# Four-layer transformer with cross attention, local attention and mixture-of-experts stages

A Trainium2 kernel in raw Bass, and a series of changes to it. Each change is traced through the code, then its result is given.

The kernel keeps the token state `x` in SBUF as 16 tiles of 128 rows and passes it through stages for attention, local attention, routing, MoE and dense experts. Each stage gives five engine functions, and the engines are ordered by semaphores wrapped in `Signal`, whose base grows by `total` each time a name is used again. An MoE stage scatters rows to `xs`, runs 23 slot tiles with two alternating buffer sets `u`, stores the results to `ys`, and gathers them into the 16 slots of `y_back` for a weighted add. The local attention loops over 4 batches: TensorE fills PSUM banks with transposes, scores, context and outputs, ScalarE and VectorE read them, and the Tanh of each output is added to `x`.

## The inputs

The reference program's inputs, by name, type and shape:

~~~text
x: float32 [4, 512, 256]
ctx_1024: float32 [4, 64, 256]
condB_tau: float32 [4]
fside_BxS2_0: float32 [4, 64]
condB_pt: float32 [4]
_lenS2: int32 [4]
L0_xcond_Wq: float32 [256, 256]
L0_xcond_bq: float32 [256]
L0_xcond_Wk: float32 [256, 256]
L0_xcond_bk: float32 [256]
L0_xcond_Wv: float32 [256, 256]
L0_xcond_bv: float32 [256]
L0_xcond_Wo: float32 [256, 256]
L0_xcond_bo: float32 [256]
L0_ffn_gate_w: float32 [256, 8]
L0_ffn_w1: float32 [8, 256, 1024]
L0_ffn_w2: float32 [8, 1024, 256]
L1_xcond_Wq: float32 [256, 256]
L1_xcond_bq: float32 [256]
L1_xcond_Wk: float32 [256, 256]
L1_xcond_bk: float32 [256]
L1_xcond_Wv: float32 [256, 256]
L1_xcond_bv: float32 [256]
L1_xcond_Wo: float32 [256, 256]
L1_xcond_bo: float32 [256]
L1_ffn_router_w: float32 [256, 8]
L1_ffn_router_b: float32 [8]
L1_ffn_routed_w1: float32 [8, 256, 128]
L1_ffn_routed_w3: float32 [8, 256, 128]
L1_ffn_routed_w2: float32 [8, 128, 256]
L1_ffn_shared_w1: float32 [2, 256, 128]
L1_ffn_shared_w3: float32 [2, 256, 128]
L1_ffn_shared_w2: float32 [2, 128, 256]
L2_xcond_W_a: float32 [256, 256]
L2_xcond_W_c: float32 [256, 512]
L2_ffn_gate_w: float32 [8, 256]
L2_ffn_gate_b: float32 [8]
L2_ffn_W1: float32 [8, 256, 1024]
L2_ffn_b1: float32 [8, 1024]
L2_ffn_W2: float32 [8, 1024, 256]
L2_ffn_b2: float32 [8, 256]
L3_xcond_Wq: float32 [256, 256]
L3_xcond_bq: float32 [256]
L3_xcond_Wk: float32 [256, 256]
L3_xcond_bk: float32 [256]
L3_xcond_Wv: float32 [256, 256]
L3_xcond_bv: float32 [256]
L3_xcond_Wo: float32 [256, 256]
L3_xcond_bo: float32 [256]
L3_ffn_router_gate: float32 [256, 8]
L3_ffn_gate_w: float32 [8, 256, 1024]
L3_ffn_up_w: float32 [8, 256, 1024]
L3_ffn_down_w: float32 [8, 1024, 256]
~~~

## The kernel

This version passes the check below. Parts that the changes do not touch are left out, as marked.

~~~python
import math
from contextlib import ExitStack
import numpy as np
import concourse.bass as bass
from concourse import mybir
FP32 = mybir.dt.float32
FP32R = mybir.dt.float32r
BF16 = mybir.dt.bfloat16
I32 = mybir.dt.int32
ALU = mybir.AluOpType
ACT = mybir.ActivationFunctionType
AX = mybir.AxisListType
P = 128
B, SEQ, D = 4, 512, 256
T = B * SEQ
TILES = T // P
TPB = SEQ // P
DC = D // P
HEADS, DK = 16, 16
HPC = HEADS // DC
PAIRS = HEADS // 2
KEYS = 64
VW = 2 * DK + 2
E = 8
F = 1024
FC = F // P
FPAIRS = FC // 2
HID = 128
SHARED = 2
E_ALL = E + SHARED
SLOTS = 256
SB = SLOTS // P
KMAX = T // SLOTS
NT = (2 * T + E * (SLOTS - 1)) // SLOTS
CAP = math.ceil(1.25 * T * 2 / E)
CAP3 = int(1.25 * ((T * 2 + E - 1) // E))
EPS = 1e-5
WINDOW, DEV_POW = 16.0, 128.0
BANK = 512
LOWEST = -3.0e38
ARENA = 15360
class Signal:
    def __init__(self, semaphore, base):
        self.sem, self.base = semaphore, base
    def __call__(self, n):
        return self.sem, self.base + n
# ... lines 47 to 54 left out
    def link(self, ins):
        self.add(ins)
        self.wait()
class Stage:
    def __init__(self, sync, gpsimd, scalar, vector, tensor):
        self.sync, self.gpsimd, self.scalar, self.vector, self.tensor = sync, gpsimd, scalar, vector, tensor
def build(nc, io, out, stages=8):
    with ExitStack() as ctx:
        def sb(name, shape, dt=FP32):
            return ctx.enter_context(nc.sbuf_tensor(name, shape, dt))
        sems = {}
        def signal(name, total):
            if name not in sems:
                sems[name] = [ctx.enter_context(nc.semaphore(name)), 0]
            entry = sems[name]
            entry[1] += total
            return Signal(entry[0], entry[1] - total)
        x = sb("x", [P, TILES, D])
        ident = sb("ident", [P, P])
        ones_row = sb("ones_row", [1, P])
        before = sb("before", [P, P], BF16)
        ones_bf = sb("ones_bf", [P, P], BF16)
        head_of = sb("head_of", [P, HPC])
# ... lines 78 to 92 left out
        def view(at, *shape, parts=P):
            n = int(np.prod(shape))
            v = arena[0:parts, at:at + n]
            if len(shape) == 1:
# ... lines 97 to 103 left out
        psum = ctx.enter_context(nc.psum_tensor("psum", [P, 8 * BANK], FP32))
        def bank(b, n=1):
            return psum[:, b * BANK:(b + n) * BANK]
        xs = nc.dram_tensor("xs_scratch", (NT * SLOTS, D), FP32).ap()
        ys = nc.dram_tensor("ys_scratch", (NT * SLOTS, D), FP32).ap()
        IN_DMAS = 3 + 2 * DC
        ROWS = P * 8
# ... lines 111 to 120 left out
                        .then_inc(s_in.sem, 16)
            sp.dma_start(tau_q[:, :], io["condB_tau"].to_broadcast([P, B])).then_inc(s_in.sem, 16)
            sp.dma_start(delta_q[:, :, :], io["fside_BxS2_0"].rearrange("(o b) k -> o b k", o=1)).then_inc(s_in.sem, 16)
            sp.wait_ge(*s_memset(8))
            for n in range(zero_dmas):
                rows = min(ROWS, NT * SLOTS - n * ROWS)
                sp.dma_start(xs[n * ROWS:n * ROWS + rows, :].rearrange("(p r) d -> p (r d)", p=P),
                             zeros[:, 0:rows // P * D]).then_inc(s_zeroed.sem, 16)
        def gpsimd(g):
            g.memset(ident[:, :], 0.0).then_inc(s_memset.sem, 1)
            g.memset(before[:, :], 1.0).then_inc(s_memset.sem, 1)
            g.memset(head_of[:, :], 1.0).then_inc(s_memset.sem, 1)
            g.memset(ones_row[:, :], 1.0).then_inc(s_memset.sem, 1)
            g.memset(ones_bf[:, :], 1.0).then_inc(s_memset.sem, 1)
            g.memset(neg_half[:, :], -0.5).then_inc(s_memset.sem, 1)
            g.memset(small[:, :], 0.0).then_inc(s_memset.sem, 1)
            g.memset(zeros, 0.0).then_inc(s_memset.sem, 1)
            g.wait_ge(*s_memset(8))
            g.affine_select(out=ident[:, :], in_=ident[:, :], compare_op=ALU.not_equal, fill=1.0,
                            base=0, pattern=[[-1, P]], channel_multiplier=1).then_inc(s_const.sem, 1)
            g.affine_select(out=before[:, :], in_=before[:, :], compare_op=ALU.is_gt, fill=0.0,
                            base=0, pattern=[[1, P]], channel_multiplier=-1).then_inc(s_const.sem, 1)
            g.affine_select(out=head_of[:, :], in_=head_of[:, :], compare_op=ALU.is_ge, fill=0.0,
                            base=0, pattern=[[-DK, HPC]], channel_multiplier=1).then_inc(s_const.sem, 1)
            g.wait_ge(*s_const(3))
            g.affine_select(out=head_of[:, :], in_=head_of[:, :], compare_op=ALU.is_ge, fill=0.0,
                            base=DK - 1, pattern=[[DK, HPC]], channel_multiplier=-1).then_inc(s_const.sem, 1)
            for t, pattern, base in ((rank_of, [[-1, E]], E), (key_no, [[1, KEYS]], 0),
                                     (tile_no, [[1, NT]], 0), (step_no, [[SLOTS, KMAX]], 0)):
                g.iota(t[:, :], pattern=pattern, base=base, channel_multiplier=0,
                       allow_small_or_imprecise_dtypes=True).then_inc(s_const.sem, 1)
        def vector(v):
            v.wait_ge(*s_in(IN_DMAS * 16))
            v.tensor_scalar(tau_q[:, :], tau_q[:, :], 1.0 / math.sqrt(DK), None, ALU.mult).then_inc(s_scaled.sem, 1)
            v.tensor_scalar(delta_q[:, :, :], delta_q[:, :, :], 1.0 / math.sqrt(DK), None, ALU.mult).then_inc(s_scaled.sem, 1)
            v.wait_ge(*s_scaled(2))
            v.wait_ge(*s_const(8))
        def tensor(t):
            t.wait_ge(*s_in(IN_DMAS * 16))
            t.wait_ge(*s_const(8))
            t.wait_ge(*s_scaled(2))
# ... lines 162 to 182 left out
        def attention(L, x_before):
            LINKS = 4 * TPB
            SPREAD = DC * B + DC + 2 * B
# ... lines 186 to 229 left out
            def gpsimd(g):
                if x_before is not None:
                    g.wait_ge(*x_before)
                else:
                    g.wait_ge(*s_zeroed(16 * zero_dmas))
                g.memset(vbd, 0.0).then_inc(s_clear.sem, 1)
                g.wait_ge(*s_clear(1))
                g.memset(vbd[0:64, :, :, 2 * DK], 1.0).then_inc(s_clear.sem, 1)
                g.memset(vbd[64:128, :, :, 2 * DK + 1], 1.0).then_inc(s_clear.sem, 1)
                with g.Fori(0, B) as i:
                    norm_gpsimd(g, i, s_var, s_rstd)
# ... lines 241 to 334 left out
            def vector(v):
                ch = Chain(v, s_ch)
                v.wait_ge(*s_k_ps(1))
                for oc in range(DC):
                    for b in range(B):
                        o = oc * 256 + b * KEYS
                        v.tensor_scalar(kt[:, oc, b * KEYS:(b + 1) * KEYS], bank(0)[:, o:o + KEYS],
                                        bk[:, oc:oc + 1], tau_q[:, b:b + 1], ALU.add, ALU.mult).then_inc(s_ch.sem, 1)
                        ch.n += 1
                v.wait_ge(*s_ch(ch.n))
                for oc in range(DC):
                    v.tensor_tensor(kbd[:, oc, :, :].rearrange("p b (h k) -> p b h k", h=HPC),
                                    kt[:, oc, 0:B * KEYS].rearrange("p (b k) -> p b k", b=B)
                                    .unsqueeze(2).to_broadcast([P, B, HPC, KEYS]),
                                    head_of[:, :].unsqueeze(1).unsqueeze(3).to_broadcast([P, B, HPC, KEYS]),
                                    ALU.mult).then_inc(s_ch.sem, 1)
                    ch.n += 1
                v.wait_ge(*s_v_ps(1))
                v.wait_ge(*s_clear(3))
                for b in range(B):
                    ps_v = bank(1 + b // 2)[:, (b % 2) * 256:(b % 2 + 1) * 256].rearrange(
                        "p (hp two k) -> p hp two k", two=2, k=DK)
                    for half in range(2):
                        rows_of = slice(64 * half, 64 * half + 64)
                        v.tensor_copy(vbd[rows_of, b, :, half * DK:(half + 1) * DK], ps_v[rows_of, :, half, :])\
                            .then_inc(s_ch.sem, 1)
                        ch.n += 1
                assert ch.n == SPREAD
                with v.Fori(0, B) as i:
                    ch = Chain(v, s_ch, SPREAD + i * LINKS)
                    norm_vector(v, ch, i, xnb, s_var, s_rstd, s_norm)
                    def shift(j):
                        m = TPB * i + j
                        v.wait_ge(*s_sc(m + 1))
                        sc = bank(4 + 2 * (j % 2), 2).rearrange("p (h k) -> p h k", k=KEYS)
                        ch.link(v.reduce_max(top[:, j % 2, :], sc, AX.X))
                        v.tensor_tensor(probs[:, j % 2, :].rearrange("p (h k) -> p h k", k=KEYS), sc,
                                        top[:, j % 2, :].unsqueeze(2).to_broadcast([P, HEADS, KEYS]),
                                        ALU.subtract).then_inc(s_sub.sem, 1)
                    shift(0)
                    for j in range(TPB):
                        m = TPB * i + j
                        if j + 1 < TPB:
                            shift(j + 1)
                        v.wait_ge(*s_pv(m + 1))
                        pv = bank(2)[:, 0:PAIRS * VW].rearrange("p (h w) -> p h w", w=VW)
                        ch.link(v.reciprocal(sums_r.rearrange("p (h two) -> p h two", two=2), pv[:, :, 2 * DK:VW]))
                        v.tensor_tensor(heads_out.rearrange("p (h k) -> p h k", k=DK).rearrange("p (h two) k -> p h two k", two=2),
                                        pv[:, :, 0:2 * DK].rearrange("p h (two k) -> p h two k", two=2),
                                        sums_r.rearrange("p (h two) -> p h two", two=2).unsqueeze(3)
                                        .to_broadcast([P, PAIRS, 2, DK]), ALU.mult).then_inc(s_o.sem, 1)
                        v.wait_ge(*s_y(m + 1))
                        v.tensor_tensor(tile_of(i, j), tile_of(i, j), bank(3)[:, D:2 * D], ALU.add).then_inc(s_x.sem, 1)
                    assert ch.n == LINKS
                v.wait_ge(*s_x(TILES))
# ... lines 390 to 414 left out
        def router(L, weight, bias, x_before):
            SEARCH = 15 if L == 3 else 0
            LOOP_LINKS = 2 * TPB
# ... lines 418 to 431 left out
            def gpsimd(g):
                with g.Fori(0, B) as i:
                    norm_gpsimd(g, i, s_var, s_rstd)
            def tensor(t):
                t.wait_ge(*s_w(16 * (2 if bias is not None else 1)))
                t.wait_ge(*x_before)
                with t.Fori(0, B) as i:
# ... lines 439 to 482 left out
            def vector(v):
# ... lines 484 to 583 left out
                v.wait_ge(*s_count(SEARCH + 2 if SEARCH else 1))
                total, place = over_tiles()
                picked = view(7168 + 12 * TILES * E, 2, TILES, E)
                if L == 2:
                    ch.link(v.tensor_tensor(picked, masks[:, :, :, :], place, ALU.mult))
                    ch.link(v.reduce_sum(slot_f[:, :, :], picked, AX.X))
                    ch.link(v.scalar_tensor_tensor(best[:, :, :], slot_f[:, :, :], CAP - 0.5, best[:, :, :], ALU.is_lt, ALU.mult))
                number, tiles, end, other, first = (counts[:, k, :] for k in range(5))
                ch.link(v.tensor_tensor(number, total[:, 0, TILES - 1, :], total[:, 1, TILES - 1, :], ALU.add))
                more = work[0].rearrange("p t e -> p (t e)")[:, 0:E * KMAX].rearrange("p (e k) -> p e k", k=KMAX)
                ch.link(v.tensor_tensor(more, number.unsqueeze(2).to_broadcast([P, E, KMAX]),
# ... lines 595 to 602 left out
                end = a
                ch.link(v.tensor_tensor(first, end, tiles, ALU.subtract))
                ch.link(v.tensor_scalar(first, first, float(SLOTS), None, ALU.mult))
                ch.link(v.tensor_tensor(work[1], place[:, 0, :, :], place[:, 1, :, :], ALU.add))
                ch.link(v.tensor_tensor(work[2], work[1], first.unsqueeze(1).to_broadcast([P, TILES, E]), ALU.add))
                ch.link(v.tensor_tensor(picked, masks[:, :, :, :], work[2].unsqueeze(1).to_broadcast([P, 2, TILES, E]), ALU.mult))
                ch.link(v.reduce_sum(slot_f[:, :, :], picked, AX.X))
# ... lines 610 to 617 left out
        def moe(L, kind, w1, w2, w3=None, b1=None, b2=None, routed=None):
            lead = 0 if w3 is not None else 1
            w_ins = [w1] + ([w3] if w3 is not None else [])
            n_in = len(w_ins)
            def parts(k):
# ... lines 623 to 625 left out
                         for u in range(2)] for m in range(n_in)]
            out_parts = [[parts(4 * n_in + 2 * u + q).rearrange("p (c o) -> p c o", c=FC) for q in range(2)]
                         for u in range(lead + 1)]
            h_part = [[h_parts[:, (2 * u + q) * 2048:(2 * u + q + 1) * 2048].rearrange("p (c s) -> p c s", c=FC)
                       for q in range(2)] for u in range(2)]
            x_part = [[xT_parts[:, (2 * u + q) * 512:(2 * u + q + 1) * 512].rearrange("p (c s) -> p c s", c=DC)
                       for q in range(2)] for u in range(2)]
            half = [(NT + 1 - u) // 2 for u in range(2)]
            per_x = 16 * (2 if b1 is not None else 1)
            s_disp = signal("moe_dispatched", 16 * 2 * TILES)
            s_raw = [signal(f"moe_raw{m}", 16 * NT) for m in range(n_in)]
            s_raw2 = signal("moe_raw_w2", 16 * NT)
            s_xin = [signal(f"moe_x_in{u}", per_x * half[u]) for u in range(2)]
            s_b2 = [signal(f"moe_b2_in{u}", 16 * half[u]) for u in range(2)] if b2 is not None else None
            s_hi = [signal(f"moe_w_high{m}", 4 * NT) for m in range(n_in)]
            s_hi2 = signal("moe_w2_high", 4 * NT)
            s_split = [signal(f"moe_w_split{m}", NT) for m in range(n_in)]
            s_split2 = signal("moe_w2_split", NT)
            s_xT_ps = [signal(f"moe_xT_in_psum{u}", half[u]) for u in range(2)]
            s_xhi, s_xsplit = signal("moe_x_high", NT), signal("moe_x_split", NT)
            s_hps = signal("moe_h_in_psum", FPAIRS * NT)
            s_act = signal("moe_activated", FPAIRS * NT)
            s_gated = signal("moe_gated", FPAIRS * NT if kind == "swiglu" else 0)
            s_hhi, s_hsplit = signal("moe_h_high", FPAIRS * NT), signal("moe_h_split", FPAIRS * NT)
            s_mm2 = [signal(f"moe_mm2{u}", half[u]) for u in range(2)]
            s_y = [signal(f"moe_y_in_sbuf{u}", half[u]) for u in range(2)]
            s_stored = [signal(f"moe_y_stored{u}", 16 * half[u]) for u in range(2)]
            GROUP, GROUPS = 4, 4
            s_back = [signal(f"moe_gathered{k}", 16 * 2 * TILES // GROUPS) for k in range(GROUPS)]
            s_comb = signal("moe_combined", 2 * TILES)
            def exists(t):
                return not isinstance(t, int) or 0 <= t < NT
            def tiles(eng, step):
                pairs = (NT - 2) // 2
                with eng.Fori(0, pairs) as it:
                    step(2 * it, 0, it)
                    step(2 * it + 1, 1, it)
                for t in range(2 * pairs, NT):
                    step(t, t % 2, t // 2)
            def sync(sp):
                sp.wait_ge(*routed)
                def expert_of(t):
                    return sp.value_load(expert[0:1, bass.ds(t, 1)] if not isinstance(t, int) else expert[0:1, t:t + 1],
                                         min_val=0, max_val=E - 1)
                def load_in(t, u, it):
                    e = expert_of(t)
                    for m in range(n_in):
                        sp.wait_ge(*s_split[m](t))
                        sp.dma_start(raw[m].rearrange("p (c f) -> p c f", c=DC),
                                     w_ins[m][bass.ds(e, 1), :, :].rearrange("a (c p) f -> p (a c) f", p=P))\
                            .then_inc(s_raw[m].sem, 16)
                    if isinstance(t, int) and t == 0:
                        sp.wait_ge(*s_disp(16 * 2 * TILES))
                    sp.wait_ge(*s_xT_ps[u](it))
                    sp.dma_start(x_rows[:, u, :, :], xs[bass.ds(t * SLOTS, SLOTS), :].rearrange("(s p) d -> p s d", p=P))\
                        .then_inc(s_xin[u].sem, 16)
                    if b1 is not None:
                        if not isinstance(t, int) or t > 0:
                            sp.wait_ge(*s_act(FPAIRS * (t - 1)))
                        sp.dma_start(b1_buf[:, u, :], b1[bass.ds(e, 1), :, :].rearrange("a p c -> p (a c)"))\
                            .then_inc(s_xin[u].sem, 16)
                def load_out(t, u, it):
                    e = expert_of(t)
                    sp.wait_ge(*s_split2(t))
                    sp.dma_start(raw[2].rearrange("p (c o) -> p c o", c=FC),
                                 w2[bass.ds(e, 1), :, :].rearrange("a (c p) o -> p (a c) o", p=P))\
                        .then_inc(s_raw2.sem, 16)
                    if b2 is not None:
                        sp.wait_ge(*s_mm2[u](it))
                        sp.dma_start(b2_buf[:, u, :], b2[bass.ds(e, 1), :]).then_inc(s_b2[u].sem, 16)
# ... lines 696 to 701 left out
            def gpsimd(g):
                g.wait_ge(*routed)
                for t in range(TILES):
                    for c in range(2):
                        g.indirect_dma_start(out=xs, out_offset=bass.IndirectOffsetOnAxis(ap=slot[:, c, t:t + 1], axis=0),
                                             in_=xn[:, t, :], in_offset=None).then_inc(s_disp.sem, 16)
                def step(t, u, it):
                    g.wait_ge(*s_y[u](it + 1))
                    g.dma_start(ys[bass.ds(t * SLOTS, SLOTS), :].rearrange("(s p) d -> p s d", p=P),
                                y_rows[:, u, :, :]).then_inc(s_stored[u].sem, 16)
                tiles(g, step)
                for u in range(2):
                    g.wait_ge(*s_stored[u](16 * half[u]))
                for t in range(TILES):
                    for c in range(2):
                        n = 2 * t + c
                        if n % GROUP == 0 and n >= GROUP * GROUPS:
                            g.wait_ge(*s_comb(n - GROUP * (GROUPS - 1)))
                        g.indirect_dma_start(out=y_back[:, n % 16, :], out_offset=None, in_=ys,
                                             in_offset=bass.IndirectOffsetOnAxis(ap=slot[:, c, t:t + 1], axis=0))\
                            .then_inc(s_back[n // GROUP % GROUPS].sem, 16)
            def tensor(t_eng):
                def product(o, pairs, first, last):
                    (ah, al), (bh, bl) = pairs
                    t_eng.matmul(o, ah, bh, start=first, stop=False)
                    t_eng.matmul(o, ah, bl, start=False, stop=False)
                    return t_eng.matmul(o, al, bh, start=False, stop=last)
                def transposes(t, u, it):
                    t_eng.wait_ge(*s_xin[u](per_x * (it + 1)))
                    t_eng.wait_ge(*s_xsplit(t))
                    for s in range(SB):
                        for c in range(DC):
                            o = bank(6)[:, c * SLOTS + s * P:c * SLOTS + (s + 1) * P]
                            ins = t_eng.transpose(o, x_rows[:, u, s, c * P:(c + 1) * P], ident[:, :])
                    ins.then_inc(s_xT_ps[u].sem, 1)
                def hidden(t, u, it):
                    for m in range(n_in):
                        t_eng.wait_ge(*s_split[m](t + 1))
                    t_eng.wait_ge(*s_xsplit(t + 1))
                    for p in range(FPAIRS):
                        for m in range(n_in):
                            k = p if n_in == 1 else 2 * m + p % 2
                            if n_in == 1 and (not isinstance(t, int) or t > 0):
                                t_eng.wait_ge(*s_act(FPAIRS * (t - 1) + p + 1))
                            if n_in == 2 and (not isinstance(t, int) or t > 0 or p >= 2):
                                t_eng.wait_ge(*(s_act, s_gated)[m](FPAIRS * t + p - 1))
                            for q in range(2):
                                f = 2 * p + q
# ... lines 750 to 754 left out
                def output(t, u, it):
                    t_eng.wait_ge(*s_split2(t + 1))
                    t_eng.wait_ge(*s_y[u](it))
                    if b2 is not None:
                        t_eng.wait_ge(*s_b2[u](16 * (it + 1)))
                    for s in range(SB):
                        o = bank(4 + u)[:, s * D:(s + 1) * D]
                        for f in range(FC):
                            if s == 0 and f % 2 == 0:
                                t_eng.wait_ge(*s_hsplit(FPAIRS * t + f // 2 + 1))
                            ins = product(o, ([h_part[u][z][:, f, s * P:(s + 1) * P] for z in range(2)],
                                              [out_parts[u * lead][z][:, f, :] for z in range(2)]),
                                          f == 0, f == FC - 1 and b2 is None)
                        if b2 is not None:
                            ins = t_eng.matmul(o, ones_row[:, :], b2_buf[:, u, :], start=False, stop=True)
                    ins.then_inc(s_mm2[u].sem, 1)
# ... lines 771 to 780 left out
            def scalar(a):
                def high(m, t, u, it, q):
                    if q == 0:
                        a.wait_ge(*s_raw[m](16 * (t + 1)))
                        if not isinstance(t, int) or t >= 2:
                            a.wait_ge(*s_hps(FPAIRS * (t - 1)))
                    a.copy(in_parts[m][u][0].rearrange("p c f -> p (c f)")[:, q * 512:(q + 1) * 512],
                           raw[m][:, q * 512:(q + 1) * 512]).then_inc(s_hi[m].sem, 1)
                def high2(t, u, it, q):
                    if q == 0:
                        a.wait_ge(*s_raw2(16 * (t + 1)))
                        if lead:
                            a.wait_ge(*s_mm2[u](it))
                        elif not isinstance(t, int) or t > 0:
                            a.wait_ge(*s_mm2[1 - u](it + u))
                    a.copy(out_parts[u * lead][0].rearrange("p c o -> p (c o)")[:, q * 512:(q + 1) * 512],
# ... lines 797 to 800 left out
                def activate(t, u, it, p):
                    a.wait_ge(*s_hps(FPAIRS * t + p + 1))
                    first = isinstance(t, int) and t == 0 and p < 2
                    if kind == "swiglu":
                        if not first:
                            a.wait_ge(*s_gated(FPAIRS * t + p - 1))
                        a.activation(h_gate[:, p % 2, :], bank(p % 2), ACT.Silu).then_inc(s_act.sem, 1)
                        return
                    if not first:
                        a.wait_ge(*s_hsplit(FPAIRS * t + p - 1))
                    if kind == "gelu":
                        a.activation(h_raw[:, p % 2, :], bank(p), ACT.Gelu_apprx_tanh).then_inc(s_act.sem, 1)
                    else:
                        for q in range(2):
                            f = 2 * p + q
                            ins = a.activation(h_raw[:, p % 2, q * SLOTS:(q + 1) * SLOTS], bank(p)[:, q * SLOTS:(q + 1) * SLOTS],
                                               ACT.Relu, bias=b1_buf[:, u, f:f + 1])
                        ins.then_inc(s_act.sem, 1)
                def evict(t, u, it):
                    a.wait_ge(*s_mm2[u](it + 1))
                    a.wait_ge(*s_stored[u](16 * it))
                    a.copy(y_rows[:, u, :, :], bank(4 + u).rearrange("p (s d) -> p s d", s=SB)).then_inc(s_y[u].sem, 1)
                for t in range(2):
                    if t == 1 and lead:
                        for q in range(4):
                            high2(0, 0, 0, q)
                    for q in range(4):
                        for m in range(n_in):
                            high(m, t, t, 0, q)
                    if t == 1:
                        for p in range(FPAIRS):
                            activate(0, 0, 0, p)
                    high_x(t, t, 0)
# ... lines 834 to 846 left out
            def vector(v):
# ... lines 848 to 865 left out
                def high_h(t, u, it, p):
                    if p == 0:
                        v.wait_ge(*s_mm2[u](it))
                    v.wait_ge(*s_act(FPAIRS * t + p + 1))
                    hi, lo = (h_part[u][z][:, 2 * p:2 * p + 2, :].rearrange("p c s -> p (c s)") for z in range(2))
                    if kind == "swiglu":
                        if not isinstance(t, int) or t > 0 or p >= 2:
                            v.wait_ge(*s_hsplit(FPAIRS * t + p - 1))
                        v.tensor_tensor(h_raw[:, p % 2, :], h_gate[:, p % 2, :], bank(2 + p % 2), ALU.mult)\
                            .then_inc(s_gated.sem, 1)
                        v.wait_ge(*s_gated(FPAIRS * t + p + 1))
                    v.tensor_copy(hi, h_raw[:, p % 2, :]).then_inc(s_hhi.sem, 1)
                def low_h(t, u, it, p):
                    hi, lo = (h_part[u][z][:, 2 * p:2 * p + 2, :].rearrange("p c s -> p (c s)") for z in range(2))
                    v.wait_ge(*s_hhi(FPAIRS * t + p + 1))
                    v.tensor_tensor(lo, h_raw[:, p % 2, :], hi.bitcast(FP32), ALU.subtract).then_inc(s_hsplit.sem, 1)
                for t in range(2):
                    if t == 1 and lead:
                        for q in range(4):
                            low2(0, 0, 0, q)
# ... lines 886 to 888 left out
                    if t == 1:
                        for p in range(FPAIRS):
                            high_h(0, 0, 0, p)
                            low_h(0, 0, 0, p)
# ... lines 893 to 901 left out
                        if exists(t + 2):
                            for m in range(n_in):
                                low(m, t + 2, u, it + 1, q)
                    if exists(t + 2):
                        low_x(t + 2, u, it + 1)
                tiles(v, step)
                for t in range(TILES):
                    for c in range(2):
                        n = 2 * t + c
                        if n % GROUP == 0:
                            v.wait_ge(*s_back[n // GROUP % GROUPS](16 * GROUP * (n // (GROUP * GROUPS) + 1)))
                        if c == 1:
                            v.wait_ge(*s_comb(n))
                        v.scalar_tensor_tensor(x[:, t, :], y_back[:, n % 16, :], best[:, c, t:t + 1], x[:, t, :],
                                               ALU.mult, ALU.add).then_inc(s_comb.sem, 1)
                v.wait_ge(*s_comb(2 * TILES))
            return Stage(sync, gpsimd, scalar, vector, tensor), s_comb(2 * TILES)
        def dense_experts(routed_w, shared_w, routed):
            n_w = E_ALL * DC * HID
            raw_w = [view(k * n_w, n_w) for k in range(3)]
# ... lines 922 to 929 left out
            N = B * E_ALL
            s_raw, s_high, s_low = signal("dense_weights", 16 * 6), signal("dense_w_high", 3), signal("dense_w_split", 3)
            s_blk, s_xT_ps, s_xhi, s_xlo = (signal("dense_block", B), signal("dense_xT_in_psum", B),
                                            signal("dense_x_high", 2 * B), signal("dense_x_split", 2 * B))
            s_hps, s_act, s_mid, s_hhi, s_hlo = (signal(f"dense_{k}", N) for k in
                                                 ("h_in_psum", "silu", "gated", "h_high", "h_split"))
            s_y, s_add = signal("dense_y", N), signal("dense_added", N * TPB)
# ... lines 937 to 946 left out
            def gpsimd(g):
                pass
            def tensor(t):
                def product(o, a, b, first, last):
                    t.matmul(o, a[0], b[0], start=first, stop=False)
                    t.matmul(o, a[0], b[1], start=False, stop=False)
                    return t.matmul(o, a[1], b[0], start=False, stop=last)
                with t.Fori(0, B) as i:
                    t.wait_ge(*s_blk(i + 1))
                    t.wait_ge(*s_add(i * (E_ALL * TPB)))
                    for j in range(TPB):
                        for c in range(DC):
                            ins = t.transpose(bank(6 + c)[:, j * P:(j + 1) * P], xnb[:, j, c * P:(c + 1) * P], ident[:, :])
                    ins.then_inc(s_xT_ps.sem, 1)
                    t.wait_ge(*s_xlo(2 * i + 2))
# ... lines 962 to 983 left out
            def scalar(a):
# ... lines 985 to 987 left out
                with a.Fori(0, B) as i:
# ... lines 989 to 992 left out
                    for e in range(E_ALL):
                        a.wait_ge(*s_hps(i * E_ALL + e + 1))
                        if e >= 2:
                            a.wait_ge(*s_mid(i * E_ALL + e - 1))
                        a.activation(silu[:, e % 2, :], bank(2 * (e % 2)), ACT.Silu).then_inc(s_act.sem, 1)
            def vector(v):
                for k in range(3):
                    v.wait_ge(*s_high(k + 1))
                    v.tensor_tensor(part[k][1], raw_w[k], part[k][0].bitcast(FP32), ALU.subtract).then_inc(s_low.sem, 1)
                with v.Fori(0, B) as i:
                    for c in range(DC):
                        v.wait_ge(*s_xhi(2 * i + c + 1))
                        v.tensor_tensor(xp[1][:, c, :], bank(6 + c), xp[0][:, c, :].bitcast(FP32),
                                        ALU.subtract).then_inc(s_xlo.sem, 1)
                    def middle(e):
                        n = i * E_ALL + e
                        v.wait_ge(*s_act(n + 1))
                        if e >= 2:
                            v.wait_ge(*s_hlo(n - 1))
                        v.tensor_tensor(h_mid[:, e % 2, :], silu[:, e % 2, :], bank(2 * (e % 2) + 1), ALU.mult)\
                            .then_inc(s_mid.sem, 1)
                        v.wait_ge(*s_mid(n + 1))
                        v.tensor_copy(hp[e % 2][0], h_mid[:, e % 2, :]).then_inc(s_hhi.sem, 1)
                        v.wait_ge(*s_hhi(n + 1))
                        v.tensor_tensor(hp[e % 2][1], h_mid[:, e % 2, :], hp[e % 2][0].bitcast(FP32), ALU.subtract)\
                            .then_inc(s_hlo.sem, 1)
                    def add(e):
                        n = i * E_ALL + e
                        v.wait_ge(*s_y(n + 1))
                        for j in range(TPB):
                            if e:
                                v.wait_ge(*s_add(TPB * (n - 1) + j + 1))
                            v.scalar_tensor_tensor(tile_of(i, j),
                                                   bank(4 + 2 * (e % 2) + j // 2)[:, (j % 2) * D:(j % 2 + 1) * D],
                                                   gates[:, bass.ds(TPB * i + j, 1), e], tile_of(i, j),
                                                   ALU.mult, ALU.add).then_inc(s_add.sem, 1)
                    middle(0)
                    for e in range(E_ALL):
                        if e + 1 < E_ALL:
                            middle(e + 1)
                        add(e)
                v.wait_ge(*s_add(N * TPB))
            return Stage(sync, gpsimd, scalar, vector, tensor), s_add(N * TPB)
        def local_attention(x_before):
# ... lines 1037 to 1043 left out
            contextT = view(7168, DC, SEQ)
            tanh = view(8192, 2, D)
            ctx_now = view(8704, D, parts=KEYS)
            centre, begin, finish, length = (view(8960 + k * B, B) for k in range(4))
            top, total, inverse = (view(8992 + k * TPB, TPB) for k in range(3))
            s_w = signal("local_weights", 16 * 5)
            s_ch = signal("local_chain", 0)
# ... lines 1051 to 1056 left out
            s_aT_ps, s_aT, s_c_ps, s_c = (signal(f"local_{k}", B) for k in ("alignT_in_psum", "alignT", "context_in_psum", "context"))
            s_y, s_tanh, s_x = (signal(f"local_{k}", TILES) for k in ("y", "tanh", "x_updated"))
            def sync(sp):
                sp.wait_ge(*x_before)
# ... lines 1061 to 1065 left out
            def gpsimd(g):
                g.wait_ge(*s_w(16 * 5))
                with g.Fori(0, B) as i:
                    norm_gpsimd(g, i, s_var, s_rstd)
                    g.wait_ge(*s_c_ps(i))
                    g.tensor_copy(ctx_now, ctx_rows[:, bass.ds(i, 1), :].rearrange("p a d -> p (a d)"))\
                        .then_inc(s_now.sem, 1)
            def tensor(t):
                t.wait_ge(*s_w(16 * 5))
                with t.Fori(0, B) as i:
                    t.wait_ge(*s_tanh(TPB * i))
                    for j in range(TPB):
                        t.wait_ge(*s_norm(TPB * i + j + 1))
                        for c in range(DC):
                            ins = t.transpose(bank(c)[:, j * P:(j + 1) * P], xnb[:, j, c * P:(c + 1) * P], ident[:, :])
                    ins.then_inc(s_xT_ps.sem, 1)
                    t.wait_ge(*s_xT(2 * i + 2))
# ... lines 1083 to 1086 left out
                        ins.then_inc(s_q_ps.sem, 1)
                    t.wait_ge(*s_q(2 * i + 2))
                    for j in range(TPB):
                        for c in range(DC):
                            ins = t.matmul(bank(4)[:, j * KEYS:(j + 1) * KEYS], qT[:, c, j * P:(j + 1) * P],
                                           ctxT[:, c, bass.ds(i, 1), 0, :].rearrange("p a k -> p (a k)"),
                                           start=(c == 0), stop=(c == DC - 1))
                    ins.then_inc(s_sc.sem, 1)
                    t.wait_ge(*s_al(i + 1))
                    t.transpose(bank(5)[:, 0:P], align[:, 0:2, :].rearrange("p j k -> p (j k)"), ident[:, :])
                    for j in range(1, TPB):
                        ins = t.transpose(bank(5)[0:KEYS, j * P:(j + 1) * P], align[:, j, :], ident[:, :])
                    ins.then_inc(s_aT_ps.sem, 1)
                    t.wait_ge(*s_aT(i + 1))
                    t.wait_ge(*s_now(i + 1))
                    for c in range(DC):
                        ins = t.matmul(bank(6 + c), ctx_now[:, c * P:(c + 1) * P], alignT, start=True, stop=True)
                    ins.then_inc(s_c_ps.sem, 1)
                    t.wait_ge(*s_c(i + 1))
                    for j in range(TPB):
                        o = bank(j)[:, 0:D]
                        for c in range(2 * DC):
                            left = contextT if c < DC else xnT
                            ins = t.matmul(o, left[:, c % DC, j * P:(j + 1) * P], wc[:, c, :],
                                           start=(c == 0), stop=(c == 2 * DC - 1))
                        ins.then_inc(s_y.sem, 1)
            def scalar(a):
                a.wait_ge(*s_dist(1))
                a.activation(gauss, gauss, ACT.Exp, scale=-1.0 / DEV_POW).then_inc(s_gauss.sem, 1)
                with a.Fori(0, B) as i:
# ... lines 1117 to 1122 left out
                    a.wait_ge(*s_less(i + 1))
                    a.activation(align, align, ACT.Exp).then_inc(s_exp.sem, 1)
                    a.wait_ge(*s_aT_ps(i + 1))
                    a.copy(alignT, bank(5)[0:KEYS, :]).then_inc(s_aT.sem, 1)
                    a.wait_ge(*s_c_ps(i + 1))
                    a.copy(contextT, bank(6, 2).rearrange("p (c s) -> p c s", c=DC)).then_inc(s_c.sem, 1)
                    for j in range(TPB):
                        a.wait_ge(*s_y(TPB * i + j + 1))
                        if j >= 2:
                            a.wait_ge(*s_x(TPB * i + j - 1))
                        a.activation(tanh[:, j % 2, :], bank(j)[:, 0:D], ACT.Tanh)\
                            .then_inc(s_tanh.sem, 1)
            def vector(v):
                v.wait_ge(*s_w(16 * 5))
                pre = Chain(v, s_ch)
                pre.link(v.tensor_copy(length, lens[:, :]))
                pre.add(v.tensor_scalar(begin, centre, -WINDOW, 0.0, ALU.add, ALU.max))
                pre.link(v.tensor_scalar(finish, centre, WINDOW, None, ALU.add))
                pre.link(v.tensor_tensor(finish, finish, length, ALU.min))
                for b in range(B):
                    pre.add(v.tensor_scalar(keep[:, b, :], key_no[:, :], begin[:, b:b + 1], None, ALU.is_ge))
                    pre.add(v.tensor_scalar(gauss[:, b, :], key_no[:, :], centre[:, b:b + 1], None, ALU.subtract))
                pre.wait()
                for b in range(B):
                    pre.add(v.scalar_tensor_tensor(keep[:, b, :], key_no[:, :], finish[:, b:b + 1], keep[:, b, :],
                                                   ALU.is_le, ALU.mult))
                pre.wait()
                pre.link(v.tensor_scalar(masked, keep, -1.0, 1e9, ALU.add, ALU.mult))
                v.tensor_tensor(gauss, gauss, gauss, ALU.mult).then_inc(s_dist.sem, 1)
                v.wait_ge(*s_gauss(1))
                LINKS = 2 * TPB + 6
                with v.Fori(0, B) as i:
                    ch = Chain(v, s_ch, pre.n + i * LINKS)
                    norm_vector(v, ch, i, xnb, s_var, s_rstd, s_norm)
                    v.wait_ge(*s_sc(i + 1))
                    def of_batch(table):
                        return table[:, bass.ds(i, 1), :].to_broadcast([P, TPB, KEYS])
                    def of_row(row):
                        return row.unsqueeze(2).to_broadcast([P, TPB, KEYS])
                    ch.link(v.tensor_tensor(align, bank(4)[:, 0:TPB * KEYS].rearrange("p (j k) -> p j k", k=KEYS),
                                            of_batch(keep), ALU.mult))
                    ch.link(v.tensor_tensor(align, align, of_batch(masked), ALU.add))
                    ch.link(v.reduce_max(top, align, AX.X))
                    v.tensor_tensor(align, align, of_row(top), ALU.subtract).then_inc(s_less.sem, 1)
                    v.wait_ge(*s_exp(i + 1))
                    ch.link(v.reduce_sum(total, align, AX.X))
                    ch.link(v.reciprocal(inverse, total))
                    ch.link(v.tensor_tensor(align, align, of_row(inverse), ALU.mult))
                    v.tensor_tensor(align, align, of_batch(gauss), ALU.mult).then_inc(s_al.sem, 1)
                    for j in range(TPB):
                        v.wait_ge(*s_tanh(TPB * i + j + 1))
                        v.tensor_tensor(tile_of(i, j), tile_of(i, j), tanh[:, j % 2, :], ALU.add).then_inc(s_x.sem, 1)
                    assert ch.n == LINKS
                v.wait_ge(*s_x(TILES))
# ... lines 1177 to 1230 left out
_TRANSPOSED = [f"L{l}_xcond_W{k}" for l in (0, 1, 3) for k in "qkvo"] + ["L2_xcond_W_c", "L2_ffn_gate_w"]
def kernel(**inputs):
# ... lines 1233 to 1244 left out
    for name, a in laid.items():
        a = np.ascontiguousarray(a)
        arrays[f"in_{name}"] = a
        io[name] = nc.dram_tensor(f"in_{name}", a.shape, mybir.dt.from_np(a.dtype), kind="ExternalInput").ap()
    out = nc.dram_tensor("out_x", (B, SEQ, D), FP32, kind="ExternalOutput").ap()
# ... lines 1250 to 1253 left out
~~~

## The check

Each version is built for the chip and then run in the instruction-level simulator with its race detector on. The run must end, and the outputs must be finite and agree with the reference within bounds. A version can fail by a data race (a PSUM bank conflict among them), a semaphore race, a deadlock, NaN or inf, wrong values, a read of memory that it has not written, or a refusal by the build. The simulator fills memory that was never written with NaN and refuses most reads of bytes that still belong to an earlier tile.

## Change 1, to the kernel above

~~~diff
--- before.py
+++ after.py
@@ -650,9 +650,7 @@
             s_mm2 = [signal(f"moe_mm2{u}", half[u]) for u in range(2)]
             s_y = [signal(f"moe_y_in_sbuf{u}", half[u]) for u in range(2)]
             s_stored = [signal(f"moe_y_stored{u}", 16 * half[u]) for u in range(2)]
-            GROUP, GROUPS = 4, 4
-            s_back = [signal(f"moe_gathered{k}", 16 * 2 * TILES // GROUPS) for k in range(GROUPS)]
-            s_comb = signal("moe_combined", 2 * TILES)
+            s_back, s_comb = signal("moe_gathered", 16 * 2 * TILES), signal("moe_combined", 2 * TILES)
             def exists(t):
                 return not isinstance(t, int) or 0 <= t < NT
             def tiles(eng, step):
@@ -680,8 +678,6 @@
                     sp.dma_start(x_rows[:, u, :, :], xs[bass.ds(t * SLOTS, SLOTS), :].rearrange("(s p) d -> p s d", p=P))\
                         .then_inc(s_xin[u].sem, 16)
                     if b1 is not None:
-                        if not isinstance(t, int) or t > 0:
-                            sp.wait_ge(*s_act(FPAIRS * (t - 1)))
                         sp.dma_start(b1_buf[:, u, :], b1[bass.ds(e, 1), :, :].rearrange("a p c -> p (a c)"))\
                             .then_inc(s_xin[u].sem, 16)
                 def load_out(t, u, it):
@@ -715,11 +711,11 @@
                 for t in range(TILES):
                     for c in range(2):
                         n = 2 * t + c
-                        if n % GROUP == 0 and n >= GROUP * GROUPS:
-                            g.wait_ge(*s_comb(n - GROUP * (GROUPS - 1)))
+                        if n >= 16:
+                            g.wait_ge(*s_comb(n - 15))
                         g.indirect_dma_start(out=y_back[:, n % 16, :], out_offset=None, in_=ys,
                                              in_offset=bass.IndirectOffsetOnAxis(ap=slot[:, c, t:t + 1], axis=0))\
-                            .then_inc(s_back[n // GROUP % GROUPS].sem, 16)
+                            .then_inc(s_back.sem, 16)
             def tensor(t_eng):
                 def product(o, pairs, first, last):
                     (ah, al), (bh, bl) = pairs
@@ -908,8 +904,7 @@
                 for t in range(TILES):
                     for c in range(2):
                         n = 2 * t + c
-                        if n % GROUP == 0:
-                            v.wait_ge(*s_back[n // GROUP % GROUPS](16 * GROUP * (n // (GROUP * GROUPS) + 1)))
+                        v.wait_ge(*s_back(16 * (n + 1)))
                         if c == 1:
                             v.wait_ge(*s_comb(n))
                         v.scalar_tensor_tensor(x[:, t, :], y_back[:, n % 16, :], best[:, c, t:t + 1], x[:, t, :],
@@ -1093,8 +1088,7 @@
                                            start=(c == 0), stop=(c == DC - 1))
                     ins.then_inc(s_sc.sem, 1)
                     t.wait_ge(*s_al(i + 1))
-                    t.transpose(bank(5)[:, 0:P], align[:, 0:2, :].rearrange("p j k -> p (j k)"), ident[:, :])
-                    for j in range(1, TPB):
+                    for j in range(TPB):
                         ins = t.transpose(bank(5)[0:KEYS, j * P:(j + 1) * P], align[:, j, :], ident[:, :])
                     ins.then_inc(s_aT_ps.sem, 1)
                     t.wait_ge(*s_aT(i + 1))
@@ -1104,7 +1098,7 @@
                     ins.then_inc(s_c_ps.sem, 1)
                     t.wait_ge(*s_c(i + 1))
                     for j in range(TPB):
-                        o = bank(j)[:, 0:D]
+                        o = bank(j // 2)[:, (j % 2) * D:(j % 2 + 1) * D]
                         for c in range(2 * DC):
                             left = contextT if c < DC else xnT
                             ins = t.matmul(o, left[:, c % DC, j * P:(j + 1) * P], wc[:, c, :],
@@ -1130,7 +1124,7 @@
                         a.wait_ge(*s_y(TPB * i + j + 1))
                         if j >= 2:
                             a.wait_ge(*s_x(TPB * i + j - 1))
-                        a.activation(tanh[:, j % 2, :], bank(j)[:, 0:D], ACT.Tanh)\
+                        a.activation(tanh[:, j % 2, :], bank(j // 2)[:, (j % 2) * D:(j % 2 + 1) * D], ACT.Tanh)\
                             .then_inc(s_tanh.sem, 1)
             def vector(v):
                 v.wait_ge(*s_w(16 * 5))
~~~

The change counts all gathers on one `s_back`, drops the `s_act` wait before the `b1_buf` load, transposes `align` tile by tile, and packs the local outputs two per bank. Two things are to be checked: whether `activate` has finished with `b1_buf[:, u, :]` before its next load, and whether `s_back` at `16 * (n + 1)` means that gather `n` has landed in `y_back`.

A load into `b1_buf[:, u, :]` for tile `t` replaces what `activate` read for tile `t - 2`. The removed wait asked for `FPAIRS * (t - 1)` activations, which is every one through that tile. The waits left before the load, `s_split[m](t)` and `s_xT_ps[u](it)`, count weight splits and transposes. The load has lost its own wait on activations, but the break below does not depend on it.

Gathers 0 to 15 are issued with no wait, since `if n >= 16:` guards it, and all add to one `s_back`. The DMA page of the Trainium skill states that 16 SDMA engines finish independently, each posting +1. Fifteen counts of gather 0 and one of gather 1 make 16, so `v.wait_ge(*s_back(16 * (n + 1)))` at `n` = 0 can pass while part of `y_back[:, 0, :]` is old. That is a semaphore race.

The packed outputs are a second fault: PE writes one half of `bank(j // 2)` while Tanh reads the other. It lies in layer 2's local attention, whose weight is `L2_xcond_W_c`. Three kinds of MoE and one dense stage over four layers leave an MoE stage before it, so the gathers are met first.

Verdict: it fails with a semaphore race.

Result: the version failed with a semaphore race.

~~~text
SemaphoreRace: DVE (I-3461) waits for semaphore $165 moe_gathered >= 16, which can be met by Pool (I-990) (incremented it to 16) and also by Pool (I-1032) (incremented it to 240): on hardware the wait may pass after either.
~~~

## Change 2, to the kernel above

~~~diff
--- before.py
+++ after.py
@@ -650,9 +650,7 @@
             s_mm2 = [signal(f"moe_mm2{u}", half[u]) for u in range(2)]
             s_y = [signal(f"moe_y_in_sbuf{u}", half[u]) for u in range(2)]
             s_stored = [signal(f"moe_y_stored{u}", 16 * half[u]) for u in range(2)]
-            GROUP, GROUPS = 4, 4
-            s_back = [signal(f"moe_gathered{k}", 16 * 2 * TILES // GROUPS) for k in range(GROUPS)]
-            s_comb = signal("moe_combined", 2 * TILES)
+            s_back, s_comb = signal("moe_gathered", 16 * 2 * TILES), signal("moe_combined", 2 * TILES)
             def exists(t):
                 return not isinstance(t, int) or 0 <= t < NT
             def tiles(eng, step):
@@ -715,11 +713,11 @@
                 for t in range(TILES):
                     for c in range(2):
                         n = 2 * t + c
-                        if n % GROUP == 0 and n >= GROUP * GROUPS:
-                            g.wait_ge(*s_comb(n - GROUP * (GROUPS - 1)))
+                        if n >= 16:
+                            g.wait_ge(*s_comb(n - 15))
                         g.indirect_dma_start(out=y_back[:, n % 16, :], out_offset=None, in_=ys,
                                              in_offset=bass.IndirectOffsetOnAxis(ap=slot[:, c, t:t + 1], axis=0))\
-                            .then_inc(s_back[n // GROUP % GROUPS].sem, 16)
+                            .then_inc(s_back.sem, 16)
             def tensor(t_eng):
                 def product(o, pairs, first, last):
                     (ah, al), (bh, bl) = pairs
@@ -908,8 +906,7 @@
                 for t in range(TILES):
                     for c in range(2):
                         n = 2 * t + c
-                        if n % GROUP == 0:
-                            v.wait_ge(*s_back[n // GROUP % GROUPS](16 * GROUP * (n // (GROUP * GROUPS) + 1)))
+                        v.wait_ge(*s_back(16 * (n + 1)))
                         if c == 1:
                             v.wait_ge(*s_comb(n))
                         v.scalar_tensor_tensor(x[:, t, :], y_back[:, n % 16, :], best[:, c, t:t + 1], x[:, t, :],
@@ -1093,8 +1090,7 @@
                                            start=(c == 0), stop=(c == DC - 1))
                     ins.then_inc(s_sc.sem, 1)
                     t.wait_ge(*s_al(i + 1))
-                    t.transpose(bank(5)[:, 0:P], align[:, 0:2, :].rearrange("p j k -> p (j k)"), ident[:, :])
-                    for j in range(1, TPB):
+                    for j in range(TPB):
                         ins = t.transpose(bank(5)[0:KEYS, j * P:(j + 1) * P], align[:, j, :], ident[:, :])
                     ins.then_inc(s_aT_ps.sem, 1)
                     t.wait_ge(*s_aT(i + 1))
@@ -1104,7 +1100,7 @@
                     ins.then_inc(s_c_ps.sem, 1)
                     t.wait_ge(*s_c(i + 1))
                     for j in range(TPB):
-                        o = bank(j)[:, 0:D]
+                        o = bank(j // 2)[:, (j % 2) * D:(j % 2 + 1) * D]
                         for c in range(2 * DC):
                             left = contextT if c < DC else xnT
                             ins = t.matmul(o, left[:, c % DC, j * P:(j + 1) * P], wc[:, c, :],
@@ -1130,7 +1126,7 @@
                         a.wait_ge(*s_y(TPB * i + j + 1))
                         if j >= 2:
                             a.wait_ge(*s_x(TPB * i + j - 1))
-                        a.activation(tanh[:, j % 2, :], bank(j)[:, 0:D], ACT.Tanh)\
+                        a.activation(tanh[:, j % 2, :], bank(j // 2)[:, (j % 2) * D:(j % 2 + 1) * D], ACT.Tanh)\
                             .then_inc(s_tanh.sem, 1)
             def vector(v):
                 v.wait_ge(*s_w(16 * 5))
~~~

The change counts all gathers on one `s_back` with a wait per gather, transposes `align` tile by tile, and packs the local attention's outputs two per PSUM bank. Two things are to be checked: whether matmuls into one half of `bank(j // 2)` leave the other half intact for its Tanh, and whether `s_back` at `16 * (n + 1)` means that gather `n` has landed in `y_back`.

For `j` = 0 the matmuls fill `bank(0)[:, 0:D]` and raise `s_y`. TensorE then goes straight on to `j` = 1 in `bank(0)[:, D:2 * D]`, while ScalarE's Tanh reads the first half. `start=(c == 0)` clears written-bits and leaves the data, but the PSUM page makes a PE write and a ScalarE read of one bank and quadrant a collision even on disjoint columns. Nothing orders the two, so this place is faulty. It lies in layer 2's local attention, whose weight is `L2_xcond_W_c`. Three kinds of MoE and one dense stage over four layers leave an MoE stage before it, whose fault is met first.

There, `if n >= 16:` lets gathers 0 to 15 go out with no wait, all adding to one `s_back`: up to 256 counts in flight. The DMA page says that each of 16 engines posts its own +1 when its share lands. At `n` = 0, `v.wait_ge(*s_back(16 * (n + 1)))` asks for 16, which counts from gathers 0 to 15 together can supply before gather 0 is whole. The multiply-add may then read stale rows of `y_back[:, 0, :]`: a semaphore race.

Verdict: it fails with a semaphore race.

Result: the version failed with a semaphore race.

~~~text
SemaphoreRace: DVE (I-3469) waits for semaphore $165 moe_gathered >= 16, which can be met by Pool (I-998) (incremented it to 16) and also by Pool (I-1040) (incremented it to 240): on hardware the wait may pass after either.
~~~

## Change 3, to the kernel above

~~~diff
--- before.py
+++ after.py
@@ -1093,8 +1093,7 @@
                                            start=(c == 0), stop=(c == DC - 1))
                     ins.then_inc(s_sc.sem, 1)
                     t.wait_ge(*s_al(i + 1))
-                    t.transpose(bank(5)[:, 0:P], align[:, 0:2, :].rearrange("p j k -> p (j k)"), ident[:, :])
-                    for j in range(1, TPB):
+                    for j in range(TPB):
                         ins = t.transpose(bank(5)[0:KEYS, j * P:(j + 1) * P], align[:, j, :], ident[:, :])
                     ins.then_inc(s_aT_ps.sem, 1)
                     t.wait_ge(*s_aT(i + 1))
~~~

The change replaces the two-tile transpose of `align[:, 0:2, :]` into `bank(5)[:, 0:P]` with a single-tile transpose, so that all `TPB` tiles go through the loop. Two things are to be checked: whether the loop writes every part of `bank(5)[0:KEYS, :]` that the copy to `alignT` reads, and whether no later reader needs rows `KEYS` to `P` of `bank(5)[:, 0:P]`.

`for j in range(TPB):` runs `j` = 0 to 3, and each transpose turns `align[:, j, :]`, 128 rows by 64 keys, into `bank(5)[0:KEYS, j * P:(j + 1) * P]`. The four column ranges are 0:128, 128:256, 256:384 and 384:512, which is the whole 512-column bank. `a.copy(alignT, bank(5)[0:KEYS, :])` reads exactly these 64 rows and 512 columns. `s_aT_ps` is raised by the last transpose, and the TensorE page has matmuls complete in program order, so one count covers all four. Every element read is written first.

Rows 64 to 127 of columns 0:128 received tile 1's keys in the version it starts from, and tile 1 already had its own transpose into rows 0:64 of columns 128:256. The copy stops at row `KEYS`, and the context matmuls read `alignT` in SBUF against `ctx_now`, built with `parts=KEYS`. The upper rows feed nothing in this path. The next pass rewrites the bank only after TensorE's `t.wait_ge(*s_aT(i + 1))`, so the copy has finished with it.

Verdict: it passes the check.

Result: the version passed the check.

## Change 4, to the kernel above

~~~diff
--- before.py
+++ after.py
@@ -1130,7 +1130,7 @@
                         a.wait_ge(*s_y(TPB * i + j + 1))
                         if j >= 2:
                             a.wait_ge(*s_x(TPB * i + j - 1))
-                        a.activation(tanh[:, j % 2, :], bank(j)[:, 0:D], ACT.Tanh)\
+                        a.activation(tanh[:, j % 2, :], bank(j // 2)[:, (j % 2) * D:(j % 2 + 1) * D], ACT.Tanh)\
                             .then_inc(s_tanh.sem, 1)
             def vector(v):
                 v.wait_ge(*s_w(16 * 5))
~~~

The change makes the local attention's Tanh read its input from `bank(j // 2)`, at column offset `(j % 2) * D`, instead of from `bank(j)[:, 0:D]`. Two things are to be checked: whether the region read for each `j` is the one that the matmuls signalled by `s_y` wrote, and whether no TensorE write touches that region until `s_tanh` reports the read done.

The matmuls that raise `s_y` write `o = bank(j)[:, 0:D]`, so the outputs for `j` = 0 to 3 lie in columns 0:256 of banks 0, 1, 2 and 3. The Tanh now reads `bank(j // 2)` at column `(j % 2) * D`. For `j` = 0 that is bank 0, columns 0:256, as written. For `j` = 1 it is bank 0, columns 256:512, and for `j` = 3 it is bank 1, columns 256:512. Those columns hold no output; the pass's transposes into `bank(c)[:, j * P:(j + 1) * P]` filled them for tiles 2 and 3. For `j` = 2 it is bank 1, columns 0:256, which is the output of tile 1. Three of the four tiles in each batch get the Tanh of foreign data.

As to order, banks 0 and 1 are next rewritten by the following pass's transposes, behind `t.wait_ge(*s_tanh(TPB * i))`. During the reads for `j` = 1 to 3 the output matmuls are in later banks or finished. Nothing collides and the data is finite, so the wrong Tanh goes quietly into `tile_of(i, j)`.

Verdict: it gives wrong values.

Result: the version gave wrong values.

~~~text
output 0 (4, 512, 256): relative error 1.144e-01 (under 2e-2 is asked for); farthest at (1, 393, 229): -3.592423677444458 for -13.801411628723145
~~~
